# A change to a kernel

A Trainium2 kernel in raw Bass. Each change is traced through the code before it is run; then its result is given, and at the end why.

## The inputs

From the reference program:

~~~python
kernel_name = 'mk_perceiver_d2_seqx_r4_5b85a5'
~~~

The reference program's inputs, by name, type and shape:

~~~text
x: float32 [64, 64, 256]
ctx_1024: float32 [64, 256, 256]
mask_BxS2_ik0: int32 [64, 256]
L0_xattn_Wq: float32 [256, 256]
L0_xattn_bq: float32 [256]
L0_xattn_Wk: float32 [256, 256]
L0_xattn_bk: float32 [256]
L0_xattn_Wv: float32 [256, 256]
L0_xattn_bv: float32 [256]
L0_xattn_Wo: float32 [256, 256]
L0_xattn_bo: float32 [256]
L0_attn_context: float32 [2, 512, 192]
L0_attn_Wq: float32 [256, 1024]
L0_attn_Wk: float32 [192, 1024]
L0_attn_Wv: float32 [192, 1024]
L0_attn_Wout: float32 [1024, 256]
L0_attn_bout: float32 [256]
L0_ffn_ew: float32 [6, 3]
L0_ffn_act_w: float32 [6]
L0_ffn_We: float32 [20, 256, 256]
L0_ffn_be: float32 [20, 256]
L0_ffn_Wq: float32 [6, 256, 256]
L0_ffn_Wk: float32 [6, 256, 256]
L0_ffn_Wv: float32 [6, 256, 256]
L0_ffn_Wo: float32 [6, 256, 256]
L0_ffn_ln_g: float32 [256]
L0_ffn_ln_b: float32 [256]
L1_attn_A: float32 [16]
L1_attn_W_b: float32 [16, 256]
L1_attn_b_b: float32 [16]
L1_attn_W_c: float32 [256, 16]
L1_attn_b_c: float32 [256]
L1_attn_D: float32 [256]
L1_attn_W_t: float32 [1, 256]
L1_attn_b_t: float32 [1]
L1_attn_W_o: float32 [256, 256]
L1_attn_b_o: float32 [256]
L1_ffn_W_fc: float32 [1024, 256]
L1_ffn_b_fc: float32 [1024]
L1_ffn_A_fc: float32 [16, 256]
L1_ffn_B_fc: float32 [1024, 16]
L1_ffn_W_proj: float32 [256, 1024]
L1_ffn_b_proj: float32 [256]
L1_ffn_A_proj: float32 [16, 1024]
L1_ffn_B_proj: float32 [256, 16]
~~~

## The kernel

This version passes the check below. Parts that the changes do not touch are left out, as marked.

~~~python
from contextlib import ExitStack
import concourse.bass as bass
from concourse import mybir
F32 = mybir.dt.float32
I32 = mybir.dt.int32
ALU = mybir.AluOpType
ACT = mybir.ActivationFunctionType
AX = mybir.AxisListType
RMAX = bass.bass_isa.ReduceOp.max
P = 128
B, S, D = 64, 64, 256
TOK = B * S
CTX = 256
DH = D // P
BLK = 512
SUB = BLK // P
NBLK = TOK // BLK
# ... lines 18 to 23 stand in the diff
    for c in range(NODES):
        n_src = min(c + 1, PREV)
# ... lines 26 to 31 left out
class Memory:
    def __init__(self, nc, ctx, stage):
        self.nc, self.ctx, self.stage = nc, ctx, stage
        self.sems = []
    def sb(self, name, shape, dt=F32):
        return self.ctx.enter_context(self.nc.sbuf_tensor(f"{self.stage}_{name}", shape, dt))
    def ps(self, name, shape):
        return self.ctx.enter_context(self.nc.psum_tensor(f"{self.stage}_{name}", shape, F32))
    def sem(self, name):
        self.sems.append(self.nc.alloc_semaphore(f"{self.stage}_{name}"))
        return self.sems[-1]
# ... lines 43 to 61 left out
def keep_clock(pe, ident, bank, count):
    for _ in range(count):
        pe.transpose(bank[:, 0:P], ident[:, :], ident[:, :])
class BlockNorm:
    def __init__(self, mem, const, bank_pair, name="", eps="eps"):
        self.ident, self.mhalf, self.eps = const["ident"], const["mhalf"], const[eps]
        self.stats = mem.sb(name + "stats", [P, SUB, 6])
        self.cell = mem.sb(name + "cell", [P, 1])
        self.mean_var = mem.sb(name + "mean_var", [P, SUB, 2])
        self.var_eps = mem.sb(name + "var_eps", [P, SUB])
        self.rstd = mem.sb(name + "rstd", [P, SUB])
        self.xn = mem.sb(name + "xn", [P, SUB, D]) if bank_pair else None
        self.banks = bank_pair
        self.stats_ready = mem.sem(name + "stats_ready")
        self.var_ready = mem.sem(name + "var_ready")
        self.eps_added = mem.sem(name + "eps_added")
        self.rstd_ready = mem.sem(name + "rstd_ready")
        self.xn_ready = mem.sem(name + "xn_ready")
        self.turned = mem.sem(name + "turned")
        self.turn_copied = mem.sem(name + "turn_copied")
    def vector_stats(self, dve, n, x):
        for s in range(SUB):
            ins = dve.bn_stats(self.stats[:, s, :], x[:, s, :])
        ins.then_inc(self.stats_ready, 1)
        dve.wait_ge(self.stats_ready, n + 1)
        dve.memset(self.cell[:, :], 0.0)
        for s in range(SUB):
            ins = dve.bn_aggr(self.mean_var[:, s, :], self.stats[:, s, :])
        ins.then_inc(self.var_ready, 1)
    def gpsimd_rstd(self, pool, n):
        pool.wait_ge(self.var_ready, n + 1)
        pool.tensor_tensor(self.var_eps[:, :], self.mean_var[:, :, 1], self.eps[:, 0:SUB], ALU.add).then_inc(self.eps_added, 1)
        pool.wait_ge(self.eps_added, n + 1)
        pool.tensor_tensor(self.rstd[:, :], self.var_eps[:, :], self.mhalf[:, 0:SUB], ALU.pow).then_inc(self.rstd_ready, 1)
    def vector_apply(self, dve, n, x, has_last, xn=None):
        xn = self.xn if xn is None else xn
# ... lines 98 to 126 left out
class FfnWeights:
# ... lines 128 to 130 left out
    HI, LO = 0, 1
    NAMES = ("fc", "proj")
    def __init__(self, mem, const, W_fc, b_fc, A_fc, B_fc, W_proj, b_proj, A_proj, B_proj):
        F32R = mybir.dt.float32r
        self.ident = const["ident"]
        self.sources = (W_fc, b_fc, A_fc, B_fc, W_proj, b_proj, A_proj, B_proj)
        F, R = W_fc.shape[0], A_fc.shape[0]
        FT = F // P
        self.F, self.FT = F, FT
        self.x_all = mem.sb("x_all", [P, NBLK * SUB, D])
# ... lines 141 to 145 left out
        self.wT = {"fc": mem.sb("wT_fc", [P, DH, F]), "proj": mem.sb("wT_proj", [P, FT, D])}
# ... lines 147 to 152 left out
        self.scale = mem.sb("scale", [P, 2])
        self.inv_scale = mem.sb("inv_scale", [P, 2])
        self.w_split = {"fc": mem.sb("ws_fc", [P, 2, DH, F], F32R), "proj": mem.sb("ws_proj", [P, 2, FT, D], F32R)}
        self.w_loaded = {name: mem.sem(f"w_loaded_{name}") for name in self.NAMES}
# ... lines 157 to 179 left out
        FT, wq, wT = self.FT, self.wq, self.wT
# ... lines 181 to 191 left out
        wT, lora_a, lora_bT, w_split = self.wT, self.lora_a, self.lora_bT, self.w_split
# ... lines 193 to 300 left out
class WideFront:
    def __init__(self, mem, context, W_q, W_k, W_v, W_out, b_out):
        self.context, self.W_q, self.W_k, self.W_v, self.W_out, self.b_out = context, W_q, W_k, W_v, W_out, b_out
        F16 = mybir.dt.float16
        self.CP, self.CT, self.KEYS = context.shape
        self.CD = self.CP * self.CT
        KEYS = self.KEYS
        self.HEADS, self.DIM = W_q.shape[1] // P, P
        self.KB = KB = KEYS // P
        self.W_LOADS = 4 * 16
        self.x_all = mem.sb("x_all", [P, NBLK * SUB, D])
        self.out_bias = mem.sb("out_bias", [P, D])
        self.w_qo = mem.sb("w_qo", [P, 2, 2 * D])
        self.w_kv = mem.sb("w_kv", [self.CP, 2, 2, self.CT, self.DIM])
        self.parts = mem.sb("parts", [P, 2, 2, KEYS], F16)
        self.probT = mem.sb("probT", [P, 2, 2, 2, 2, KB, P], F16)
        self.c_sb = self.parts[0:self.CP, :, :, :].rearrange("p x a k -> p (x a k)").bitcast(F32).rearrange("p (t k) -> p t k", t=self.CT)
        self.w_v_all = self.probT[0:self.CP, 0, 0].rearrange("p s a k q -> p (s a k q)").bitcast(F32).rearrange("p (t i) -> p t i", t=self.CT)
        self.w_k_all = self.probT[0:self.CP, 0, 1].rearrange("p s a k q -> p (s a k q)").bitcast(F32).rearrange("p (t i) -> p t i", t=self.CT)
# ... lines 320 to 331 stand in the diff
            sp.dma_start(self.w_kv[:, par, at, :, :], w[:, col].rearrange("(t p) i -> p t i", p=self.CP)).then_inc(self.w_loaded[par], 16)
        sp.dma_start(self.w_qo[:, par, 0:D].rearrange("p (t i) -> p t i", i=self.DIM),
                     self.W_q[:, col].rearrange("(t p) i -> p t i", p=P)).then_inc(self.w_loaded[par], 16)
        sp.dma_start(self.w_qo[:, par, D:2 * D], self.W_out[col, :]).then_inc(self.w_loaded[par], 16)
    def load(self, sp):
        sp.dma_start(self.c_sb, self.context).then_inc(self.c_loaded, 16)
# ... lines 338 to 340 left out
        sp.dma_start(self.out_bias[:, :], self.b_out.partition_broadcast(P)).then_inc(self.bias_loaded, 16)
        self.weights(sp, 0, 1)
    def clear_top(self, dve):
        dve.memset(self.top[:, :], 0.0).then_inc(self.top_set, 1)
    def find_top(self, dve, m):
        dve.wait_ge(self.top_set, 1)
        if m == 0:
            dve.wait_ge(self.c_loaded, 16)
        else:
# ... lines 350 to 355 stand in the diff
        self.sources = (ew, act_w, W_pairs, b_columns)
        MAT = W_pairs.shape[2] // 2
# ... lines 358 to 363 left out
        self.w_loaded = mem.sem("w_loaded")
# ... lines 365 to 372 left out
def stage_masked_attention(nc, mem, const, front, common, x_in, ctx_in, mask_in, W_turned, b_columns, b_o):
    HEADS, DIM = 16, 16
    HALF_HEADS = P // DIM
    PAIRS = HEADS // 2
    KT = CTX // P
    UNITS = TOK // P
    STEPS = PAIRS
    PER_BATCH = STEPS // 2
    ROW, ROWS = 4, 2 * DIM
# ... lines 382 to 384 left out
    HI, LO = 0, 1
    PASSES = ((HI, HI), (HI, LO), (LO, HI))
    F32R = mybir.dt.float32r
    ident, mhalf = const["ident"], const["mhalf"]
    x_all = front.x_all
    score = [mem.ps(f"score{i}", [P, 512]) for i in range(ROW)]
# ... lines 391 to 403 stand in the diff
    mean_var = mem.sb("mean_var", [P, 2])
    var_eps = mem.sb("var_eps", [P, 1])
    rstd = mem.sb("rstd", [P, 1])
    xn = mem.sb("xn", [P, D])
    xnT = mem.sb("xnT", [P, DH, P])
    w_kv = mem.sb("w_kv", [P, 2, 2, DH, D], F32R)
# ... lines 410 to 414 left out
    prob = common[:, 0:2 * PAIRS * CTX].rearrange("p (b r c) -> p b r c", b=2, r=PAIRS)
# ... lines 416 to 418 left out
    probT = common[:, 2 * PAIRS * CTX:].rearrange("p (t i k q) -> p t i k q", t=STEPS, i=2, k=KT)
    parity = mem.sb("parity", [P, 2])
    oT = mem.sb("oT", [P, 2, DH, P])
    w_loaded = mem.sem("w_loaded")
# ... lines 423 to 429 left out
    stats_ready = mem.sem("stats_ready")
    var_ready = mem.sem("var_ready")
# ... lines 432 to 434 left out
    xn_ready = mem.sem("xn_ready")
# ... lines 436 to 438 left out
    ctx_split = mem.sem("ctx_split")
# ... lines 440 to 447 left out
    v_copied = mem.sem("v_copied")
# ... lines 449 to 461 left out
    y_ready = mem.sem("y_ready")
    block = mem.block()
    W_LOADS = 3
    Q, K, V, O = range(4)
# ... lines 466 to 505 left out
    def _(pool):
# ... lines 507 to 515 left out
            pool.tensor_tensor(var_eps[:, :], mean_var[:, 1:2], const["eps"][:, 0:1], ALU.add).then_inc(eps_added, 1)
            pool.wait_ge(eps_added, u + 1)
            pool.tensor_tensor(rstd[:, :], var_eps[:, :], mhalf[:, 0:1], ALU.pow).then_inc(rstd_ready, 1)
        def normalise(u, k):
            if positive(u):
                pool.wait_ge(in_turned, u)
            pool.wait_ge(rstd_ready, u + 1)
            pool.tensor_tensor(xn[:, :], x_of(u), mean_var[:, 0:1].to_broadcast([P, D]), ALU.subtract).then_inc(centred, 1)
            pool.wait_ge(centred, u + 1)
            pool.tensor_tensor(xn[:, :], xn[:, :], rstd[:, :].to_broadcast([P, D]), ALU.mult).then_inc(xn_ready, 1)
# ... lines 526 to 539 left out
        def body(u, k, first, last):
# ... lines 541 to 551 left out
            if not last and has_second(u):
                inverse_std(u + 2)
                normalise(u + 2, k)
# ... lines 555 to 560 stand in the diff
        pool.wait_ge(prep_step, 1)
        for part in (HI, LO):
            spread(0, 0, part)
        pool.wait_ge(w_loaded, 16 * W_LOADS)
        inverse_std(1)
        normalise(1, 1)
# ... lines 567 to 570 left out
    def _(pe):
        keep_clock(pe, ident, score[0], 24)
        pe.wait_ge(w_loaded, 16 * W_LOADS)
# ... lines 574 to 655 left out
        def body(u, k, first, last):
# ... lines 657 to 659 left out
                attend_batch(u - 1, 1 - k, 1)
# ... lines 661 to 667 stand in the diff
            turn_probs(u, 3)
# ... lines 669 to 706 left out
    def _(act):
# ... lines 708 to 720 left out
        def copy_q(v_):
# ... lines 722 to 724 left out
            for oh in range(DH):
                ins = act.activation(qT[:, HI, oh].rearrange("p b q -> p (b q)"), ring[1][:, oh * P:(oh + 1) * P], ACT.Identity, bias=bias[:, Q, oh:oh + 1])
# ... lines 727 to 733 left out
        def exp(u, t):
            b, s = t // PER_BATCH, t % PER_BATCH
            act.wait_ge(min_found, u * STEPS + t + 1)
            for i in range(2):
                p = s * 2 + i
                ins = act.activation(prob[:, b, p, :], prob[:, b, p, :], ACT.Exp, bias=row_min[:, b, p:p + 1], scale=-1.0,
# ... lines 740 to 746 left out
        def body(u, k, first, last):
# ... lines 748 to 759 left out
            exp(u, 6)
# ... lines 761 to 767 stand in the diff
                copy_v(u + 1, 1 - k, 0)
            copy_turned(u, 7)
            if not last:
                exp(u + 1, 2)
# ... lines 772 to 777 stand in the diff
        copy_k(0, 0, 0)
# ... lines 779 to 787 left out
    def _(dve):
# ... lines 789 to 824 left out
        def q_lo(v_):
            dve.wait_ge(q_hi, v_ + 1)
            for oh in range(DH):
                lo, hi = (qT[:, part, oh].rearrange("p b q -> p (b q)") for part in (LO, HI))
                ins = low_biased(lo, ring[1][:, oh * P:(oh + 1) * P], bias[:, Q, oh:oh + 1], hi)
# ... lines 830 to 846 left out
        def invert(u, t):
# ... lines 848 to 850 left out
            dve.reciprocal(inv_sum[:, b, two], row_sum[:, b, two]).then_inc(inv_ready, 1)
        def finish(u, k):
            dve.wait_ge(bias_added, u + 1)
            dve.wait_ge(y_mm, u + 2)
            dve.tensor_tensor(x_of(u), ring[0][:, 0:D], x_of(u), ALU.add).then_inc(y_ready, 1)
        def body(u, k, first, last):
            if not last:
                read_mask(u + 1, 1 - k)
            copy_turned(u, 0)
# ... lines 860 to 888 stand in the diff
            if not last:
                find_min(u + 1, 1 - k, 1)
                invert(u + 1, 0)
# ... lines 892 to 899 stand in the diff
        ln_stats(0, 0)
        dve.wait_ge(w_hi, 1)
        merge = "p n h o -> p n (h o)"
        low(w_kv[:, :, LO].rearrange(merge), wT[:, K:V + 1].rearrange(merge), w_kv[:, :, HI].rearrange(merge)).then_inc(w_lo, 1)
        ctx_lo(0, 0)
        read_mask(0, 0)
        dve.wait_ge(w_loaded, 16 * W_LOADS)
        dve.tensor_copy(oT[:, 0], bias[:, V, :].unsqueeze(2).to_broadcast([P, DH, P])).then_inc(prep_step, 1)
# ... lines 908 to 913 stand in the diff
        ln_stats(1, 1)
# ... lines 915 to 921 left out
        pick(UNITS - 1, 1, 1)
        finish(UNITS - 1, 1)
# ... lines 924 to 930 stand in the diff
    FIRST_QUERY, FIRST_SCORES = 2, (4, 5)
    W_LOADS = front.W_LOADS
    KV = 4
    HI, LO = 0, 1
    PASSES = ((HI, HI), (HI, LO), (LO, HI))
# ... lines 936 to 945 stand in the diff
    pv_ps = mem.ps("pv", [P, HALF])
    misc_ps = mem.ps("misc", [P, 512])
    pv_banks = (pv_ps, turn_ps[0][:, 0:HALF])
# ... lines 949 to 961 stand in the diff
    row_max = mem.sb("row_max", [P, 2])
# ... lines 963 to 995 stand in the diff
    bias_added = mem.sem("bias_added")
# ... lines 997 to 1008 left out
    inv_ready = mem.sem("inv_ready")
# ... lines 1010 to 1019 stand in the diff
    y_ready = mem.sem("y_ready")
# ... lines 1021 to 1052 left out
    def xn_of(n):
        return xn_front[:, n] if n < FRONT else xn_ahead
# ... lines 1055 to 1058 left out
    def first_bank(i):
        return score[:, i // 2, i % 2 * 512:(i % 2 + 1) * 512]
    @block.sync
    def _(sp):
# ... lines 1063 to 1084 left out
        def store(n):
            sp.wait_ge(y_added, n * 2 + ((HEADS - 1) * NBLK + 1) * 2)
            sp.dma_start(block_rows(x_out[n * BLK:(n + 1) * BLK, :]), x_all[:, n * SUB:(n + 1) * SUB, :]).then_inc(y_stored, 16)
        for h in range(HEADS):
            for n in range(NBLK):
                unit(h // 2, h % 2, n, n % 2, "close" if n == NBLK - 1 and h + 1 < HEADS else "mid")
        for n in (NBLK - 2, NBLK - 1):
            store(n)
# ... lines 1093 to 1113 stand in the diff
            if s >= 2:
                pool.wait_ge(turned[LO][s - 2], u * 16 + 16)
            elif not isinstance(u, int) or u >= 1:
                pool.wait_ge(turned[LO][s + 2], u * 16)
            pool.tensor_tensor(parts[:, s % 2, LO, :], prob[:, s % 2, :], parts[:, s % 2, HI, :], ALU.subtract).then_inc(part_lo, 1)
        for u in range(NBLK):
# ... lines 1120 to 1126 stand in the diff
                take_rest(u, s)
    @block.tensor
    def _(pe):
        def kv(par, i, bank):
            if i < 2:
                for j, (a, b) in enumerate(PASSES):
                    for c in range(CT):
                        mm = pe.matmul(bank, w_kv_split[:, par, a, 0, c, :], cT[:, b, c, i * 512:(i + 1) * 512],
                                       start=(j == 0 and c == 0), stop=(j == 2 and c == CT - 1))
            else:
                for k in range(KB // 2):
                    kb = (i - 2) * (KB // 2) + k
                    for j, (a, b) in enumerate(PASSES):
                        for c in range(CT):
                            mm = pe.matmul(bank[:, k * DIM:(k + 1) * DIM], cT[:, a, c, kb * P:(kb + 1) * P], w_kv_split[:, par, b, 1, c, :],
                                           start=(j == 0 and c == 0), stop=(j == 2 and c == CT - 1))
            mm.then_inc(kv_ready, 1)
# ... lines 1144 to 1180 left out
        def unit(pair, par, n, u_par, edge):
# ... lines 1182 to 1186 left out
            for s in range(SUB):
# ... lines 1188 to 1214 left out
                if edge in KV_AT and s < 2:
                    i = KV_AT[edge][s]
                    if s == 0:
                        pe.wait_ge(kv_w_lo, h * 2 + 4)
                        pe.wait_ge(y_added, u * 2 - 2)
                    pe.wait_ge(kv_lo, (h + 1) * KV + i)
                    kv(1 - par, i, misc_ps[:, :])
                if edge != "first" and s >= 2:
                    if edge in KV_AT and s == 2:
# ... lines 1224 to 1246 stand in the diff
        pe.wait_ge(kv_lo, KV)
        pe.wait_ge(q_lo, 1)
# ... lines 1249 to 1253 left out
        for hf in range(2):
            half = UNITS * 2 - 2 + hf
            pe.wait_ge(y_added, half)
            project_out(half, hf, 1)
    @block.scalar
    def _(act):
# ... lines 1260 to 1268 stand in the diff
        def query_hi(u, u_par):
# ... lines 1270 to 1282 stand in the diff
        def output_hi(half, hf):
            act.wait_ge(pv_ready, half + 3)
            act.activation(oT[:, hf, HI, :], pv_banks[hf][:, :], ACT.Copy, scale=v_up).then_inc(o_hi, 1)
# ... lines 1286 to 1301 left out
        def unit(pair, par, n, u_par, edge):
            h, u = head_and_unit(pair, par, n)
            g = u * SUB
            ahead = block_ahead(pair, par, n)
            for s in range(SUB):
# ... lines 1307 to 1320 left out
                if s == 0 and ahead is not None:
                    normalise(ahead)
                if edge != "first" and s == 1:
                    output_hi(u * 2 - 2, 0)
                if edge in KV_AT and s < 2:
                    i = KV_AT[edge][s]
# ... lines 1327 to 1349 stand in the diff
        take_leading(0, 0)
        walk(act, unit)
        for hf in range(2):
            output_hi(UNITS * 2 - 2 + hf, hf)
    @block.vector
    def _(dve):
        def low(dst, src, hi):
            return dve.tensor_tensor(dst, src, hi.bitcast(F32), ALU.subtract)
        def weights_lo(count, par):
            dve.wait_ge(w_hi, count)
# ... lines 1360 to 1370 stand in the diff
        def query_lo(u, u_par):
            dve.wait_ge(q_hi, u + 1)
            dve.scalar_tensor_tensor(qT[:, u_par, LO, :], query_ps[:, :], Q_DOWN, qT[:, u_par, HI, :], ALU.mult, ALU.subtract).then_inc(q_lo, 1)
# ... lines 1374 to 1377 left out
        def add_output(half, hf, n, u_par):
            dve.wait_ge(y_ready, half + 1)
            for s in range(hf * 2, hf * 2 + 2):
                x = x_all[:, rows(n * SUB + s, 1), :].rearrange("p s d -> p (s d)")
                ins = dve.scalar_tensor_tensor(x, misc_ps[:, s % 2 * D:(s % 2 + 1) * D], inv_sum[:, u_par, s:s + 1], x, ALU.mult, ALU.add)
            ins.then_inc(y_added, 1)
# ... lines 1384 to 1392 left out
        def unit(pair, par, n, u_par, edge):
# ... lines 1394 to 1396 left out
            ahead = block_ahead(pair, par, n)
            for s in range(SUB):
# ... lines 1399 to 1407 left out
                if s >= 2 and ahead is not None:
                    turned_lo(ahead, s - 2, query_ps)
                if s == 0 and edge != "last":
                    query_lo(u + 1, 1 - u_par)
# ... lines 1412 to 1423 stand in the diff
                    add_output(u * 2 - 1, 1, block_before, 1 - u_par)
# ... lines 1425 to 1427 left out
        def turned_lo(n, t, bank):
# ... lines 1429 to 1482 stand in the diff
        walk(dve, unit)
        for hf in range(2):
            output_lo(UNITS * 2 - 2 + hf, hf)
            add_output(UNITS * 2 - 2 + hf, hf, NBLK - 1, 1)
def stage_cell(nc, mem, const, front, x_in, W_own, ln_g, ln_b, x_out):
    HEADS = 8
    DIM = D // HEADS
    ROW = HEADS // DH
# ... lines 1491 to 1493 left out
    ident = const["ident"]
# ... lines 1495 to 1497 left out
    HI, LO = 0, 1
    PASSES = ((HI, HI), (HI, LO), (LO, HI))
    F32R = mybir.dt.float32r
    MAT = DH * D
    EDGE_AT, OUT_AT, FUSED_AT, SET = 0, MAT, 2 * MAT, 5 * MAT
    score = [mem.ps(f"score{i}", [P, 512]) for i in range(ROW)]
    ring = [mem.ps(f"ring{i}", [P, 512]) for i in range(2)]
# ... lines 1505 to 1519 left out
    xn = mem.sb("xn", [P, 2, SUB, D])
# ... lines 1521 to 1523 left out
    prob = front.common[:, 0:2 * ROW * BLK].rearrange("p (x r t) -> p x r t", x=2, r=ROW)
    probT = front.common[:, 2 * ROW * BLK:3 * ROW * BLK].rearrange("p (r t) -> p r t", r=ROW)
# ... lines 1526 to 1532 left out
    w_loaded, raw_loaded = front.w_loaded, front.raw_loaded
# ... lines 1534 to 1565 left out
    y_ready = mem.sem("y_ready")
    y_stored = [mem.sem(f"y_stored{i}") for i in range(2)]
    block = mem.block()
    W_LOADS = 3
    PAIRS = 3 * NODES
# ... lines 1571 to 1586 left out
    EARLY = ROW // 2
    RING_SLOT, RING_LAST, RING_END, RING_AHEAD = 6, 8, 6, 2 * DH + EARLY
    LATE_AT, EARLY_AT, Q_AT = 0, ROW - EARLY, ROW
# ... lines 1590 to 1645 left out
        for X in range(2):
# ... lines 1647 to 1684 left out
        def turn_input(blk, X, banks=score):
# ... lines 1686 to 1699 left out
        def project_k(c, X, halves=range(DH)):
# ... lines 1701 to 1868 left out
        def copy_input(proj, X, banks=score):
# ... lines 1870 to 1872 left out
        def copy_k(proj, c, halves=range(DH)):
# ... lines 1874 to 1980 left out
        for X in range(2):
# ... lines 1982 to 1984 left out
        def normalise(blk, X, turned):
            dve.wait_ge(x_loaded, (blk + 1) * 16)
            norm.vector_stats(dve, blk, x_ln)
            if turned is not None:
                dve.wait_ge(proj_ready, turned)
            norm.vector_apply(dve, blk, x_ln, False, xn[:, X])
        def low(dst, src, hi, bias=None):
# ... lines 1992 to 2025 left out
        def input_rest(blk, X, banks=score):
# ... lines 2027 to 2111 left out
def stage_context_attention(nc, mem, const, x_in, ctx_even, ctx_odd, x_out):
    PAIR = 2 * S
    UNITS = TOK // PAIR
    NBUF = 8
    KT = CTX // P
    ident, mhalf = const["ident"], const["mhalf"]
    x_sb = mem.sb("x", [P, NBUF, D])
    HALF = 2 * KT * D
    ctx_both = mem.sb("ctx", [P, NBUF // 2, 3 * HALF])
    stats = mem.sb("stats", [P, 2, 6])
    cell = mem.sb("cell", [P, 1])
    mean_var = mem.sb("mean_var", [P, NBUF, 2])
    var_eps = mem.sb("var_eps", [P, 2, 1])
    rstd = mem.sb("rstd", [P, NBUF, 1])
    xn = mem.sb("xn", [P, 2, D])
# ... lines 2127 to 2129 left out
    neg_max = mem.sb("neg_max", [P, 2])
    prob = mem.sb("prob", [P, 2, CTX])
    row_sum = mem.sb("row_sum", [P, 2])
    inv_sum = mem.sb("inv_sum", [P, 2])
    probT = mem.sb("probT", [P, 2, KT, P])
# ... lines 2135 to 2141 left out
    var_ready = mem.sem("var_ready")
    stats_ready = mem.sem("stats_ready")
    eps_added = mem.sem("eps_added")
    rstd_ready = mem.sem("rstd_ready")
    xn_ready = mem.sem("xn_ready")
# ... lines 2147 to 2157 left out
    y_ready = mem.sem("y_ready")
# ... lines 2159 to 2172 left out
        at = 0 if even(k) else HALF
# ... lines 2174 to 2204 left out
            pool.tensor_tensor(var_eps[:, k % 2, :], mean_var[:, k, 1:2], const["eps"][:, 0:1], ALU.add).then_inc(eps_added, 1)
# ... lines 2206 to 2367 left out
def stage_scan(nc, mem, const, ffn, x_in, A, W_b, b_b, W_c, b_c, D_skip, W_t, b_t, W_o, b_o):
# ... lines 2369 to 2371 left out
    EARLY = 4
    HI, LO = 0, 1
# ... lines 2374 to 2376 left out
    ident = const["ident"]
    bank = [mem.ps(f"bank{i}", [P, 512]) for i in range(8)]
# ... lines 2379 to 2396 left out
    x_all = ffn.x_all
# ... lines 2398 to 2404 left out
    w_loaded = mem.sem("w_loaded")
# ... lines 2406 to 2421 left out
    y_ready = mem.sem("y_ready")
# ... lines 2423 to 2588 left out
        def stats_of(n):
            if isinstance(n, int) and n < EARLY:
                dve.wait_ge(x_loaded[n], 16)
            else:
                dve.wait_ge(rest_loaded, 16)
            norm.vector_stats(dve, n, of_block(n))
# ... lines 2595 to 2653 left out
def stage_ffn(nc, mem, const, ffn, x_out):
    F, FT = ffn.F, ffn.FT
    HI, LO = 0, 1
    PASSES = ((HI, HI), (HI, LO), (LO, HI))
    F32R = mybir.dt.float32r
    bank = [mem.ps(f"bank{i}", [P, 512]) for i in range(8)]
    turn_banks, fc_banks, out_banks = bank[0:2], bank[2:6], bank[6:8]
    norm = BlockNorm(mem, const, turn_banks)
    x_all, w_split, fc_bias = ffn.x_all, ffn.w_split, ffn.fc_bias
# ... lines 2663 to 2671 left out
    y_ready = mem.sem("y_ready")
# ... lines 2673 to 2749 left out
        def normalise(n):
            norm.vector_stats(dve, n, of_block(n))
            norm.vector_apply(dve, n, of_block(n), not isinstance(n, int) or n > 0)
# ... lines 2753 to 2788 left out
        mem = Memory(nc, outer, "const")
        const = {"ident": mem.sb("ident", [P, P])} | {n: mem.sb(n, [P, 8]) for n in ("mhalf", "eps", "eps_cell")}
# ... lines 2791 to 2822 left out
    ctx = a.pop("ctx_1024").reshape(B // 2, 2, CTX // P, P, D).transpose(0, 3, 1, 2, 4).reshape(B // 2, P, -1)
# ... lines 2824 to 2852 left out
~~~

## The check

Each version is built for the chip and then run in the instruction-level simulator with its race detector on. The run must end, and the outputs must be finite and agree with the reference within bounds. A version can fail by a data race, a semaphore race, a deadlock, NaN or inf, wrong values, a read of memory that it has not written, or a refusal by the build. The simulator fills memory that was never written with NaN and refuses most reads of bytes that still belong to an earlier tile.

## Change 1, to the kernel above

~~~diff
--- before.py
+++ after.py
@@ -18,6 +18,7 @@
 LN_EPS = 1e-5
 CELL_EPS = 1e-6
 NODES, PREV = 6, 5
+WIDE_SHARP = 1.5
 def cell_edges():
     edge, source = [], []
     first_edge = 0
@@ -320,12 +321,47 @@
         self.w_q_all = self.probT[:, 1, 1].rearrange("p s a k q -> p (s a k q)").bitcast(F32).rearrange("p (t i) -> p t i", t=DH)
         self.top_row = self.probT[0:4, 1, 0].rearrange("p s a k q -> p (s a k q)").bitcast(F32)[:, 0:P]
         self.top = mem.sb("top", [P, 4])
+        self.cT_home = mem.sb("cT", [P, 2, self.CT, KEYS], F16)
+        self.prob = mem.sb("prob", [P, 2, KEYS])
+        self.w_split_home = mem.sb("w_split", [P, 4 * KEYS], F16)
+        self.cT = self.cT_home[0:self.CP]
+        halves = 8 * self.CT * self.DIM
+        self.w_kv_split = self.w_split_home[0:self.CP, 0:halves].rearrange("p (x a w t i) -> p x a w t i", x=2, a=2, w=2, t=self.CT)
+        self.w_q_split = self.w_split_home[:, halves:halves + 4 * D].rearrange("p (x a i) -> p x a i", x=2, a=2)
+        self.xn_front = self.prob[:, :, :].rearrange("p x (s d) -> p x s d", d=D)
+        self.stats = mem.sb("stats", [P, NBLK * SUB, 6])
+        self.mean_var = mem.sb("mean_var", [P, NBLK * SUB, 2])
+        self.var_eps = mem.sb("var_eps", [P, NBLK * SUB])
+        self.neg_mean = mem.sb("neg_mean", [P, NBLK * SUB])
+        self.rstd = mem.sb("rstd", [P, NBLK * SUB])
+        self.shift = mem.sb("shift", [P, NBLK * SUB])
+        self.all_top = mem.sb("all_top", [4, 1])
+        self.up = mem.sb("up", [P, 4])
+        self.down = mem.sb("down", [P, 4])
+        self.qk_up = mem.sb("qk_up", [P, 2])
+        self.s_up = mem.sb("s_up", [P, 2])
+        self.v_up = mem.sb("v_up", [P, 1])
         self.c_loaded = mem.sem("c_loaded")
         self.bias_loaded = mem.sem("bias_loaded")
         self.w_loaded = [mem.sem(f"w_loaded{i}") for i in range(2)]
         self.all_loaded = mem.sem("all_loaded")
         self.top_set = mem.sem("top_set")
         self.top_found = mem.sem("top_found")
+        self.top_turned = mem.sem("top_turned")
+        self.top_spread = mem.sem("top_spread")
+        self.top_shared = mem.sem("top_shared")
+        self.scale_step = mem.sem("scale_step")
+        self.c_hi = mem.sem("c_hi")
+        self.c_lo = mem.sem("c_lo")
+        self.kv_w_hi = mem.sem("kv_w_hi")
+        self.kv_w_lo = mem.sem("kv_w_lo")
+        self.stats_ready = mem.sem("stats_ready")
+        self.var_ready = mem.sem("var_ready")
+        self.var_step = mem.sem("var_step")
+        self.shift_ready = mem.sem("shift_ready")
+        self.xn_ready = mem.sem("xn_ready")
+    C_AT, V_AT, K_AT, Q_AT = (slice(m, m + 1) for m in range(4))
+    TOP = 2.0 ** 14
     def weights(self, sp, pair, par):
         col = rows((pair * 2 + par) * self.DIM, self.DIM)
         for at, w in ((0, self.W_k), (1, self.W_v)):
@@ -350,6 +386,71 @@
             dve.wait_ge(self.all_loaded, 48)
         of = (self.c_sb, self.w_v_all, self.w_k_all, self.w_q_all)[m]
         dve.tensor_reduce(self.top[0:of.shape[0], m:m + 1], of, AX.XY, ALU.max, apply_absolute_value=True).then_inc(self.top_found, 1)
+    def tensor_turn_top(self, pe, bank, ident):
+        pe.wait_ge(self.top_found, 4)
+        pe.transpose(bank[0:4, 0:P], self.top[:, :], ident[:, :]).then_inc(self.top_turned, 1)
+    def vector_spread_top(self, dve, bank):
+        dve.wait_ge(self.top_turned, 1)
+        dve.tensor_reduce(self.all_top[:, :], bank[0:4, 0:P], AX.X, ALU.max).then_inc(self.top_spread, 1)
+        dve.wait_ge(self.top_spread, 1)
+        dve.tensor_scalar(self.top_row[:, :], self.all_top[:, :].to_broadcast([4, P]), 1.0, None, ALU.mult).then_inc(self.top_spread, 1)
+    def tensor_share_top(self, pe, bank, ident):
+        pe.wait_ge(self.top_spread, 2)
+        pe.transpose(bank[:, P:P + 4], self.top_row[:, :], ident[0:4, 0:4]).then_inc(self.top_shared, 1)
+    def vector_scales(self, dve, bank):
+        dve.wait_ge(self.top_shared, 1)
+        dve.tensor_scalar(self.up[:, :], bank[:, P:P + 4], 1.0 / self.TOP, 1e-34, ALU.mult, ALU.max).then_inc(self.scale_step, 1)
+        dve.wait_ge(self.scale_step, 1)
+        dve.reciprocal(self.down[:, :], self.up[:, :]).then_inc(self.scale_step, 1)
+    def vector_rescales(self, dve, sharp):
+        up = self.up
+        dve.wait_ge(self.scale_step, 2)
+        dve.tensor_scalar(self.v_up[:, :], up[:, self.V_AT], up[:, self.C_AT], self.CD * self.TOP, ALU.mult, ALU.mult).then_inc(self.scale_step, 1)
+        dve.tensor_scalar(self.qk_up[:, 0:1], up[:, self.K_AT], up[:, self.C_AT], self.CD * self.TOP, ALU.mult, ALU.mult).then_inc(self.scale_step, 1)
+        dve.wait_ge(self.scale_step, 4)
+        dve.tensor_scalar(self.s_up[:, 0:1], self.qk_up[:, 0:1], up[:, self.Q_AT], sharp * D, ALU.mult, ALU.mult).then_inc(self.scale_step, 1)
+        dve.wait_ge(self.scale_step, 5)
+        dve.tensor_scalar(self.s_up[:, 1:2], self.s_up[:, 0:1], -1.0, None, ALU.mult).then_inc(self.scale_step, 1)
+    def scalar_context_hi(self, act):
+        act.wait_ge(self.c_loaded, 16)
+        act.wait_ge(self.scale_step, 2)
+        for c in range(self.CT):
+            act.activation(self.cT[:, 0, c, :], self.c_sb[:, c, :], ACT.Copy, scale=self.down[0:self.CP, self.C_AT]).then_inc(self.c_hi, 1)
+    def vector_context_lo(self, dve, c):
+        dve.wait_ge(self.c_hi, c + 1)
+        dve.scalar_tensor_tensor(self.cT[:, 1, c, :], self.c_sb[:, c, :], self.down[0:self.CP, self.C_AT], self.cT[:, 0, c, :],
+                                 ALU.mult, ALU.subtract).then_inc(self.c_lo, 1)
+    def scalar_kv_weights_hi(self, act, par):
+        for at, of in ((0, self.K_AT), (1, self.V_AT)):
+            act.activation(self.w_kv_split[:, par, 0, at], self.w_kv[:, par, at], ACT.Copy, scale=self.down[0:self.CP, of]).then_inc(self.kv_w_hi, 1)
+    def vector_kv_weights_lo(self, dve, count, par):
+        dve.wait_ge(self.kv_w_hi, count)
+        for at, of in ((0, self.K_AT), (1, self.V_AT)):
+            dve.scalar_tensor_tensor(self.w_kv_split[:, par, 1, at], self.w_kv[:, par, at], self.down[0:self.CP, of],
+                                     self.w_kv_split[:, par, 0, at], ALU.mult, ALU.subtract).then_inc(self.kv_w_lo, 1)
+    def vector_stats(self, dve, n):
+        for s in range(n * SUB, (n + 1) * SUB):
+            ins = dve.bn_stats(self.stats[:, s, :], self.x_all[:, s, :])
+        ins.then_inc(self.stats_ready, 1)
+        dve.wait_ge(self.stats_ready, n + 1)
+        for s in range(n * SUB, (n + 1) * SUB):
+            ins = dve.bn_aggr(self.mean_var[:, s, :], self.stats[:, s, :])
+        ins.then_inc(self.var_ready, 1)
+    def gpsimd_rstd(self, pool, n, const):
+        at = slice(n * SUB, (n + 1) * SUB)
+        pool.wait_ge(self.var_ready, n + 1)
+        pool.tensor_scalar(self.neg_mean[:, at], self.mean_var[:, at, 0], -1.0, None, ALU.mult).then_inc(self.var_step, 1)
+        pool.tensor_tensor(self.var_eps[:, at], self.mean_var[:, at, 1], const["eps"][:, 0:SUB], ALU.add).then_inc(self.var_step, 1)
+        pool.wait_ge(self.var_step, n * 3 + 2)
+        pool.tensor_tensor(self.rstd[:, at], self.var_eps[:, at], const["mhalf"][:, 0:SUB], ALU.pow).then_inc(self.var_step, 1)
+        pool.wait_ge(self.var_step, n * 3 + 3)
+        pool.tensor_tensor(self.shift[:, at], self.neg_mean[:, at], self.rstd[:, at], ALU.mult).then_inc(self.shift_ready, 1)
+    def scalar_normalise(self, act, n, xn):
+        act.wait_ge(self.shift_ready, n + 1)
+        for s in range(SUB):
+            at = n * SUB + s
+            ins = act.activation(xn[:, s, :], self.x_all[:, at, :], ACT.Identity, bias=self.shift[:, at:at + 1], scale=self.rstd[:, at:at + 1])
+        ins.then_inc(self.xn_ready, 1)
 class CellFront:
     RAW = 8
     def __init__(self, mem, ew, act_w, W_pairs, b_columns):
@@ -391,13 +492,14 @@
     turn = mem.ps("turn", [P, 512])
     heads = mem.ps("heads", [P, 512])
     ring = [mem.ps(f"ring{i}", [P, 512]) for i in range(2)]
-    wT = mem.sb("wT", [P, 4, DH, D])
+    spare = ring[1]
+    wT = front.w_split_home[:, :].bitcast(F32).rearrange("p (n h o) -> p n h o", n=4, h=DH)
     bias = mem.sb("bias", [P, 3, DH])
     out_bias = mem.sb("out_bias", [P, D])
     head_mask = mem.sb("head_mask", [P, HALF_HEADS])
-    ctx_sb = mem.sb("ctx", [P, 2, DH, 2 * CTX])
-    mask_sb = mem.sb("mask", [P, 2, 2 * CTX], I32)
-    shut = mem.sb("shut", [P, 2, 2, CTX])
+    ctx_sb = front.cT_home[:, :, :, :].rearrange("p a t k -> p (a t k)").bitcast(F32).rearrange("p (k h c) -> p k h c", k=2, h=DH)
+    mask_sb = front.prob[:, 0, :].bitcast(I32).rearrange("p (k c) -> p k c", k=2)
+    shut = front.prob[:, 1, :].rearrange("p (k b c) -> p k b c", k=2, b=2)
     stats = mem.sb("stats", [P, 6])
     cell = mem.sb("cell", [P, 1])
     score_cell = mem.sb("score_cell", [P, 1])
@@ -555,6 +657,8 @@
             if not last:
                 scale_probs(u + 1, 0)
             add_bias(u, k)
+            if last:
+                front.gpsimd_rstd(pool, 0, const)
         pool.wait_ge(pool_set, 3)
         inverse_std(0)
         normalise(0, 0)
@@ -661,7 +765,12 @@
             if not last:
                 project_q(nxt)
             turn_probs(u, 1)
+            if last:
+                pe.wait_ge(v_copied, UNITS * 2)
+                front.tensor_turn_top(pe, spare, ident)
             scores(u, k, 1)
+            if last:
+                front.tensor_share_top(pe, spare, ident)
             turn_probs(u, 2)
             if not last:
                 project_k(nxt, 0)
@@ -761,7 +870,13 @@
             if not last:
                 copy_k(u + 1, 1 - k, 1)
             exp(u, 7)
+            if last:
+                act.wait_ge(ctx_split, UNITS)
+                front.scalar_context_hi(act)
             copy_turned(u, 5)
+            if last:
+                act.wait_ge(front.w_loaded[0], front.W_LOADS)
+                front.scalar_kv_weights_hi(act, 0)
             if not last:
                 exp(u + 1, 0)
                 exp(u + 1, 1)
@@ -772,6 +887,8 @@
                 if has_second(u):
                     copy_x(u + 2)
                 copy_v(u + 1, 1 - k, 1)
+            else:
+                front.scalar_normalise(act, 0, front.xn_front[:, 0])
         split_ctx(0, 0)
         copy_x(0)
         copy_q(0)
@@ -860,29 +977,40 @@
             invert(u, 2)
             if not first:
                 pick(u - 1, 1 - k, 1)
-            if not last:
+            if last:
+                front.vector_spread_top(dve, spare)
+            else:
                 ctx_lo(u + 1, 1 - k)
             invert(u, 3)
             find_min(u, k, 4)
             if not last:
                 q_lo(u + 1)
             find_min(u, k, 5)
+            if last:
+                front.vector_scales(dve, spare)
             invert(u, 4)
             if not last and has_second(u):
                 ln_stats(u + 2, k)
             find_min(u, k, 6)
             find_min(u, k, 7)
             invert(u, 5)
-            if not last:
+            if last:
+                front.vector_rescales(dve, WIDE_SHARP * front.DIM ** -0.5)
+            else:
                 k_lo(u + 1, 1 - k, 0)
             copy_turned(u, 4)
             invert(u, 6)
             if not last:
                 k_lo(u + 1, 1 - k, 1)
             invert(u, 7)
+            if last:
+                dve.wait_ge(y_ready, SUB)
+                front.vector_stats(dve, 0)
             pick(u, k, 0)
             if not first:
                 finish(u - 1, 1 - k)
+            if last:
+                front.vector_context_lo(dve, 0)
             if not last:
                 find_min(u + 1, 1 - k, 0)
             copy_turned(u, 6)
@@ -892,8 +1020,11 @@
                 find_min(u + 1, 1 - k, 2)
                 find_min(u + 1, 1 - k, 3)
                 invert(u + 1, 1)
-            if isinstance(u, int):
-                front.find_top(dve, u if u <= 1 else u - UNITS + 4)
+            else:
+                front.vector_context_lo(dve, 1)
+                front.vector_kv_weights_lo(dve, 2, 0)
+            if isinstance(u, int) and not last:
+                front.find_top(dve, u + 1 if u <= 1 else 3)
         front.clear_top(dve)
         dve.wait_ge(pool_set, 3)
         dve.tensor_reduce(parity[:, :], head_mask[:, :].rearrange("p (r o) -> p o r", o=2), AX.X, ALU.add).then_inc(prep_step, 1)
@@ -908,6 +1039,7 @@
         q_lo(0)
         dve.wait_ge(y_mm, 1)
         dve.tensor_tensor(out_bias[:, :], heads[:, 0:D], out_bias[:, :], ALU.add).then_inc(prep_step, 1)
+        front.find_top(dve, 0)
         for oh in range(DH):
             k_lo(0, 0, oh)
         dve.wait_ge(w_loaded, 16 * W_LOADS)
@@ -924,7 +1056,6 @@
 def stage_wide_attention(nc, mem, const, front, cell_front, x_out):
     CD, KEYS, HEADS, DIM = front.CD, front.KEYS, front.HEADS, front.DIM
     KB, CP, CT = front.KB, front.CP, front.CT
-    SHARP = 1.5 * DIM ** -0.5
     HALF = BLK // 2
     UNITS = HEADS * NBLK
     FRONT = 2
@@ -936,10 +1067,9 @@
     F32R = mybir.dt.float32r
     F16 = mybir.dt.float16
     LIFT = 15 * 0.6931471805599453
-    TOP = 2.0 ** 14
     XN = 2.0 ** 10
     Q_DOWN = 1.0 / (XN * D)
-    KV_DOWN = 1.0 / (CD * TOP)
+    KV_DOWN = 1.0 / (CD * front.TOP)
     ident = const["ident"]
     score = mem.ps("score", [P, 2, KEYS])
     turn_ps = [mem.ps(f"turn{i}", [P, 512]) for i in range(2)]
@@ -949,13 +1079,12 @@
     query_ps = turn_ps[1]
     KV_AT = {"keys": {0: 0, 1: 1}, "close": {0: 2, 1: 3}}
     x_all, w_qo, w_kv, out_bias = front.x_all, front.w_qo, front.w_kv, front.out_bias
-    parts, probT, c_sb, top, top_row = front.parts, front.probT, front.c_sb, front.top, front.top_row
-    c_loaded, bias_loaded, w_loaded, top_found = front.c_loaded, front.bias_loaded, front.w_loaded, front.top_found
+    parts, probT, cT, prob = front.parts, front.probT, front.cT, front.prob
+    w_q_split, w_kv_split = front.w_q_split, front.w_kv_split
+    bias_loaded, w_loaded = front.bias_loaded, front.w_loaded
+    c_lo, kv_w_lo, xn_ready, scale_step = front.c_lo, front.kv_w_lo, front.xn_ready, front.scale_step
     xnT = mem.sb("xnT", [P, 2, DH, TOK], F16)
-    cT = mem.sb("cT", [CP, 2, CT, KEYS], F16)
-    w_q_split = mem.sb("w_q_split", [P, 2, 2, D], F16)
     w_o_split = mem.sb("w_o_split", [P, 2, 2, D], F32R)
-    w_kv_split = mem.sb("w_kv_split", [CP, 2, 2, 2, CT, DIM], F16)
     kT = mem.sb("kT", [P, 2, 2, KEYS], F16)
     v = mem.sb("v", [P, 2, 2, KB, DIM], F16)
     qT = mem.sb("qT", [P, 2, 2, BLK], F16)
@@ -963,33 +1092,11 @@
     neg_max = mem.sb("neg_max", [P, 2])
     row_sum = mem.sb("row_sum", [P, 2, SUB])
     inv_sum = mem.sb("inv_sum", [P, 2, SUB])
-    prob = mem.sb("prob", [P, 2, KEYS])
-    all_top = mem.sb("all_top", [4, 1])
-    up = mem.sb("up", [P, 4])
-    down = mem.sb("down", [P, 4])
-    qk_up = mem.sb("qk_up", [P, 2])
-    s_up = mem.sb("s_up", [P, 2])
-    v_up_col = mem.sb("v_up", [P, 1])
-    C_AT, V_AT, K_AT, Q_AT = (slice(m, m + 1) for m in range(4))
-    v_up = v_up_col[:, :]
+    down, s_up, v_up = front.down, front.s_up, front.v_up[:, :]
+    Q_AT = front.Q_AT
     oT = mem.sb("oT", [P, 2, 2, HALF], F32R)
-    xn_front = prob[:, :, :].rearrange("p x (s d) -> p x s d", d=D)
+    xn_front = front.xn_front
     xn_ahead = v[:, 1].rearrange("p a k d -> p (a k d)").bitcast(F32).rearrange("p (s d) -> p s d", d=D)
-    stats = mem.sb("stats", [P, NBLK * SUB, 6])
-    mean_var = mem.sb("mean_var", [P, NBLK * SUB, 2])
-    var_eps = mem.sb("var_eps", [P, NBLK * SUB])
-    neg_mean = mem.sb("neg_mean", [P, NBLK * SUB])
-    rstd = mem.sb("rstd", [P, NBLK * SUB])
-    shift = mem.sb("shift", [P, NBLK * SUB])
-    c_hi = mem.sem("c_hi")
-    c_lo = mem.sem("c_lo")
-    kv_w_hi = mem.sem("kv_w_hi")
-    kv_w_lo = mem.sem("kv_w_lo")
-    stats_ready = mem.sem("stats_ready")
-    var_ready = mem.sem("var_ready")
-    var_step = mem.sem("var_step")
-    shift_ready = mem.sem("shift_ready")
-    xn_ready = mem.sem("xn_ready")
     xn_turned = mem.sem("xn_turned")
     xn_hi = mem.sem("xn_hi")
     xn_lo = mem.sem("xn_lo")
@@ -1010,10 +1117,6 @@
     part_hi = mem.sem("part_hi")
     part_lo = mem.sem("part_lo")
     turned = [[mem.sem(f"turned{part}{s}") for s in range(SUB)] for part in range(2)]
-    top_turned = mem.sem("top_turned")
-    top_spread = mem.sem("top_spread")
-    top_shared = mem.sem("top_shared")
-    scale_step = mem.sem("scale_step")
     pv_ready = mem.sem("pv_ready")
     o_hi = mem.sem("o_hi")
     o_lo = mem.sem("o_lo")
@@ -1093,21 +1196,12 @@
         sp.wait_ge(y_stored, 16 * NBLK)
     @block.gpsimd
     def _(pool):
-        def rstd_of(n):
-            at = slice(n * SUB, (n + 1) * SUB)
-            pool.wait_ge(var_ready, n + 1)
-            pool.tensor_scalar(neg_mean[:, at], mean_var[:, at, 0], -1.0, None, ALU.mult).then_inc(var_step, 1)
-            pool.tensor_tensor(var_eps[:, at], mean_var[:, at, 1], const["eps"][:, 0:SUB], ALU.add).then_inc(var_step, 1)
-            pool.wait_ge(var_step, n * 3 + 2)
-            pool.tensor_tensor(rstd[:, at], var_eps[:, at], const["mhalf"][:, 0:SUB], ALU.pow).then_inc(var_step, 1)
-            pool.wait_ge(var_step, n * 3 + 3)
-            pool.tensor_tensor(shift[:, at], neg_mean[:, at], rstd[:, at], ALU.mult).then_inc(shift_ready, 1)
         def add_bias(n):
             pool.wait_ge(xn_ready, n + 1)
             x = x_all[:, n * SUB:(n + 1) * SUB, :]
             pool.tensor_tensor(x, x, out_bias[:, :].unsqueeze(1).to_broadcast([P, SUB, D]), ALU.add).then_inc(bias_added, 1)
-        for n in range(FRONT + 1):
-            rstd_of(n)
+        for n in range(1, FRONT + 1):
+            front.gpsimd_rstd(pool, n, const)
         pool.wait_ge(bias_loaded, 16)
         def take_rest(u, s):
             pool.wait_ge(part_hi, u * SUB + s + 1)
@@ -1120,7 +1214,7 @@
             for s in range(SUB):
                 take_rest(u, s)
             if u + FRONT + 1 < NBLK:
-                rstd_of(u + FRONT + 1)
+                front.gpsimd_rstd(pool, u + FRONT + 1, const)
             add_bias(u)
         with pool.Fori(NBLK, UNITS) as u:
             for s in range(SUB):
@@ -1224,23 +1318,18 @@
                         pe.wait_ge(kv_lo, (h + 1) * KV + KV_AT[edge][1] + 1)
                     pe.wait_ge(y_added, u * 2 - 4 + s)
                     project_out(u * 2 - 4 + s, s - 2, before)
-        pe.wait_ge(top_found, 4)
-        pe.transpose(misc_ps[0:4, 0:P], top[:, :], ident[:, :]).then_inc(top_turned, 1)
-        keep_clock(pe, ident, pv_ps, 24)
-        pe.wait_ge(top_spread, 2)
-        pe.transpose(misc_ps[:, P:P + 4], top_row[:, :], ident[0:4, 0:4]).then_inc(top_shared, 1)
         pe.wait_ge(xn_ready, 1)
         for t in range(DH):
             turn_half(0, t, turn_ps[t])
-        keep_clock(pe, ident, pv_ps, 8)
         pe.wait_ge(c_lo, CT)
         pe.wait_ge(kv_w_lo, 2)
-        for i in range(KV):
+        for i in range(KV - 1):
             kv(0, i, first_bank(i))
         pe.wait_ge(xn_ready, 2)
         for t in range(DH):
             pe.wait_ge(xn_lo, t + 1)
             turn_half(1, t, turn_ps[t])
+        kv(0, KV - 1, first_bank(KV - 1))
         pe.wait_ge(xn_lo, FRONT * DH)
         pe.wait_ge(w_lo, 2)
         query(0, 0)
@@ -1260,9 +1349,6 @@
         def weights_hi(head, par):
             act.activation(w_q_split[:, par, HI, :], w_qo[:, par, 0:D], ACT.Copy, scale=down[:, Q_AT]).then_inc(w_hi, 1)
             act.activation(w_o_split[:, par, HI, :], w_qo[:, par, D:2 * D], ACT.Copy).then_inc(w_hi, 1)
-        def kv_weights_hi(par):
-            for at, of in ((0, K_AT), (1, V_AT)):
-                act.activation(w_kv_split[:, par, HI, at], w_kv[:, par, at], ACT.Copy, scale=down[0:CP, of]).then_inc(kv_w_hi, 1)
         def kv_hi_part(par, i, bank, count):
             act.wait_ge(kv_ready, count)
             act.activation(kv_dst(par, i, HI), bank, ACT.Copy, scale=KV_DOWN).then_inc(kv_hi, 1)
@@ -1270,13 +1356,9 @@
             act.wait_ge(q_ready, u + 1)
             act.activation(qT[:, u_par, HI, :], query_ps[:, :], ACT.Copy, scale=Q_DOWN).then_inc(q_hi, 1)
         def normalise(n):
-            act.wait_ge(shift_ready, n + 1)
             if n > FRONT:
                 act.wait_ge(xn_turned, n * DH)
-            for s in range(SUB):
-                at = n * SUB + s
-                ins = act.activation(xn_of(n)[:, s, :], x_all[:, at, :], ACT.Identity, bias=shift[:, at:at + 1], scale=rstd[:, at:at + 1])
-            ins.then_inc(xn_ready, 1)
+            front.scalar_normalise(act, n, xn_of(n))
         def turned_hi(n, t, bank):
             act.wait_ge(xn_turned, n * DH + t + 1)
             act.activation(xnT[:, HI, t, n * BLK:(n + 1) * BLK], bank[:, :], ACT.Copy, scale=XN).then_inc(xn_hi, 1)
@@ -1327,23 +1409,19 @@
                     kv_hi_part(1 - par, i, misc_ps[:, :], (h + 1) * KV + i + 1)
                 if edge == "split" and s == 1:
                     act.wait_ge(w_loaded[1 - par], (pair + par + 1) * W_LOADS)
-                    kv_weights_hi(1 - par)
+                    front.scalar_kv_weights_hi(act, 1 - par)
                 if edge == "keys" and s == 2:
                     weights_hi(h + 1, 1 - par)
-        normalise(0)
-        act.wait_ge(scale_step, 2)
-        for c in range(CT):
-            act.activation(cT[:, HI, c, :], c_sb[:, c, :], ACT.Copy, scale=down[0:CP, C_AT]).then_inc(c_hi, 1)
-        act.wait_ge(w_loaded[0], W_LOADS)
-        kv_weights_hi(0)
         for t in range(DH):
             turned_hi(0, t, turn_ps[t])
+        weights_hi(0, 0)
+        kv_hi_part(0, 0, first_bank(0), 1)
         normalise(1)
-        weights_hi(0, 0)
-        for i in range(KV):
+        for i in range(1, KV - 1):
             kv_hi_part(0, i, first_bank(i), i + 1)
         for t in range(DH):
             turned_hi(1, t, turn_ps[t])
+        kv_hi_part(0, KV - 1, first_bank(KV - 1), KV)
         act.wait_ge(scale_step, 6)
         query_hi(0, 0)
         exp(0, 0, 0)
@@ -1360,11 +1438,6 @@
             dve.scalar_tensor_tensor(w_q_split[:, par, LO, :], w_qo[:, par, 0:D], down[:, Q_AT], w_q_split[:, par, HI, :],
                                      ALU.mult, ALU.subtract).then_inc(w_lo, 1)
             low(w_o_split[:, par, LO, :], w_qo[:, par, D:2 * D], w_o_split[:, par, HI, :]).then_inc(w_lo, 1)
-        def kv_weights_lo(count, par):
-            dve.wait_ge(kv_w_hi, count)
-            for at, of in ((0, K_AT), (1, V_AT)):
-                dve.scalar_tensor_tensor(w_kv_split[:, par, LO, at], w_kv[:, par, at], down[0:CP, of], w_kv_split[:, par, HI, at],
-                                         ALU.mult, ALU.subtract).then_inc(kv_w_lo, 1)
         def kv_lo_part(par, i, bank, count):
             dve.wait_ge(kv_hi, count)
             dve.scalar_tensor_tensor(kv_dst(par, i, LO), bank, KV_DOWN, kv_dst(par, i, HI), ALU.mult, ALU.subtract).then_inc(kv_lo, 1)
@@ -1412,12 +1485,12 @@
                 if edge != "first" and s == 1:
                     output_lo(u * 2 - 2, 0)
                 if s == 1 and ahead is not None and ahead + 1 < NBLK:
-                    stats_of(ahead + 1)
+                    front.vector_stats(dve, ahead + 1)
                 if edge in KV_AT and s < 2:
                     i = KV_AT[edge][s]
                     kv_lo_part(1 - par, i, misc_ps[:, :], (h + 1) * KV + i + 1)
                 if edge == "split" and s == 1:
-                    kv_weights_lo(h * 2 + 4, 1 - par)
+                    front.vector_kv_weights_lo(dve, h * 2 + 4, 1 - par)
                 if edge == "keys" and s == 2:
                     weights_lo(h * 2 + 4, 1 - par)
                 if edge != "first" and s == 3:
@@ -1429,54 +1502,18 @@
             dve.wait_ge(xn_hi, n * DH + t + 1)
             block = slice(n * BLK, (n + 1) * BLK)
             dve.scalar_tensor_tensor(xnT[:, LO, t, block], bank[:, :], XN, xnT[:, HI, t, block], ALU.mult, ALU.subtract).then_inc(xn_lo, 1)
-        def stats_of(n):
-            for s in range(n * SUB, (n + 1) * SUB):
-                ins = dve.bn_stats(stats[:, s, :], x_all[:, s, :])
-            ins.then_inc(stats_ready, 1)
-            dve.wait_ge(stats_ready, n + 1)
-            for s in range(n * SUB, (n + 1) * SUB):
-                ins = dve.bn_aggr(mean_var[:, s, :], stats[:, s, :])
-            ins.then_inc(var_ready, 1)
-        def spread_top():
-            dve.wait_ge(top_turned, 1)
-            dve.tensor_reduce(all_top[:, :], misc_ps[0:4, 0:P], AX.X, ALU.max).then_inc(top_spread, 1)
-            dve.wait_ge(top_spread, 1)
-            dve.tensor_scalar(top_row[:, :], all_top[:, :].to_broadcast([4, P]), 1.0, None, ALU.mult).then_inc(top_spread, 1)
-        def find_scales():
-            dve.wait_ge(top_shared, 1)
-            dve.tensor_scalar(up[:, :], misc_ps[:, P:P + 4], 1.0 / TOP, 1e-34, ALU.mult, ALU.max).then_inc(scale_step, 1)
-            dve.wait_ge(scale_step, 1)
-            dve.reciprocal(down[:, :], up[:, :]).then_inc(scale_step, 1)
-            dve.wait_ge(scale_step, 2)
-        def find_rescales():
-            dve.tensor_scalar(v_up, up[:, V_AT], up[:, C_AT], CD * TOP, ALU.mult, ALU.mult).then_inc(scale_step, 1)
-            dve.tensor_scalar(qk_up[:, 0:1], up[:, K_AT], up[:, C_AT], CD * TOP, ALU.mult, ALU.mult).then_inc(scale_step, 1)
-            dve.wait_ge(scale_step, 4)
-            dve.tensor_scalar(s_up[:, 0:1], qk_up[:, 0:1], up[:, Q_AT], SHARP * D, ALU.mult, ALU.mult).then_inc(scale_step, 1)
-            dve.wait_ge(scale_step, 5)
-            dve.tensor_scalar(s_up[:, 1:2], s_up[:, 0:1], -1.0, None, ALU.mult).then_inc(scale_step, 1)
-            dve.wait_ge(scale_step, 6)
-        def context_lo(c):
-            dve.wait_ge(c_hi, c + 1)
-            dve.scalar_tensor_tensor(cT[:, LO, c, :], c_sb[:, c, :], down[0:CP, C_AT], cT[:, HI, c, :], ALU.mult, ALU.subtract).then_inc(c_lo, 1)
-        dve.memset(qk_up[:, :], 0.0).then_inc(pv_ready, 2)
-        stats_of(0)
-        spread_top()
-        stats_of(1)
-        find_scales()
-        for c in range(CT):
-            context_lo(c)
-        kv_weights_lo(2, 0)
+        dve.memset(neg_max[:, :], 0.0).then_inc(pv_ready, 2)
+        front.vector_stats(dve, 1)
         for t in range(DH):
             turned_lo(0, t, turn_ps[t])
-        find_rescales()
         weights_lo(2, 0)
-        for i in range(KV):
+        for i in range(KV - 1):
             kv_lo_part(0, i, first_bank(i), i + 1)
         for t in range(DH):
             turned_lo(1, t, turn_ps[t])
-        stats_of(FRONT)
+        kv_lo_part(0, KV - 1, first_bank(KV - 1), KV)
         query_lo(0, 0)
+        front.vector_stats(dve, FRONT)
         for s in range(2):
             find_max(s, s)
         invert_sum(0, 0, 0)
~~~

### Trace

1. Hunks in order.
 - `WIDE_SHARP` replaces `SHARP`.
 - `WideFront` gains `cT_home`, `prob`, `w_split_home`, the stats and scale columns and 13 semaphores, plus methods moved from the wide stage.
 - Masked stage: `spare = ring[1]`; `wT`, `ctx_sb`, `mask_sb`, `shut` become views of the front buffers.
 - Pool: `gpsimd_rstd(pool, 0, const)` in the last unit.
 - PE: two transposes into `spare` in the last unit.
 - ACT: context hi, K/V weight hi and block-0 normalise in the last unit.
 - DVE: spread, scales, rescales, stats(0), context lo and weight lo; `find_top` moves one place earlier.
 - Wide stage: declarations dropped, prologue shortened, `kv(0, 3)` moved behind block 1's turns, `neg_max` memset instead of `qk_up`.

2. Shapes. `kv` uses two 512-column halves, so KEYS is 1024. `cT_home` holds 2*CT*1024 halves; with CT = 2 that is 2048 fp32, equal to 2*2*512 for `ctx_sb`. `w_split_home` holds 4096 halves = 2048 fp32 = 4*2*256 for `wT`. `prob[:, 0]` is 1024 = 2*512 for the mask; `prob[:, 1]` is 2*2*256 for `shut`. In the wide views, `halves` = 8*2*128 = 2048, and 2048+1024 = 3072 fits 4096. All legal.

3. Space. The masked stage loses 8192+8192+4096+4096 bytes and the front gains 3*8192, so it is level but for small columns. The wide stage gains 8192-(2048+4096) = 2048 bytes. The totals cannot be formed from the printed lines.

4. Does `w_kv_split` par 0 destroy a live `wT`? Its x = 0 part is halves 0:1024, fp32 0:512, which is `wT[:, Q]` only. Q's last use is `project_q(31)`, issued in unit 30. ACT's `copy_q(31)` reads that product from `ring[1]` before ACT reaches the unit-31 write; DVE's `q_lo` waits `q_hi`. `wT[:, O]` lies at halves 3072:4096, which no split view covers. Closed.

5. Does `cT` overwrite `ctx_sb` early? ACT runs `act.wait_ge(ctx_split, UNITS)` first. DVE's `ctx_lo(31)` is issued in unit 30, and ACT has also passed `exp(31, 7)`, whose `min_found` increment follows it on DVE. The Trainium skill gives VectorE as strict FIFO, and the increment is attached to the later instruction. Context loads after unit 31 have no unit to serve. Closed even without the hidden increment line.

6. Does `xn_front[:, 0]` overwrite a mask in use? It is `prob[:, 0]`, the `mask_sb` bytes. `read_mask(31)` is in DVE's unit 30. ACT's write waits `shift_ready` 1, from the pool after `var_ready` 1, from DVE's `vector_stats(0)` in unit 31. `shut`, still needed by `find_min(31, 7)`, is `prob[:, 1]`, next written by `normalise(1)` in the next stage. Closed.

7. Is block 0 of x final? UNITS = 32, one column of `x_all` per unit. `dve.wait_ge(y_ready, SUB)` asks for 4, so `finish(0..3)` is done. ACT's read is ordered through the DVE-pool chain. Pool's `add_bias(31)` touches column 31. Closed.

8. `find_top`. Old calls at u = 0, 1, 30, 31 gave m = 0..3. New: 0 in the prologue, then 1, 2, 3 at u = 0, 1, 30. `top_found` reaches 4 before PE's wait. The prologue call waits `c_loaded`; the SP position of `front.load` is left out, so it cannot be tested.

9. `ring[1]` on PE: is anyone still reading it? `pe.wait_ge(v_copied, UNITS * 2)` = 64: `copy_v` runs twice per unit, 32 units. `q_lo(31)` and ACT's Q copy precede the K and V projections that reuse resources, and `scores(31, k, 0)` needs their results. `finish` reads `ring[0]`. Then PE writes columns 0:128, DVE reduces after `top_turned`, PE writes 128:132 after `top_spread` 2, and DVE reads after `top_shared`. Each handover of the bank is waited on, so no collision appears. The `v_copied` increments themselves are left out.

10. Cycle search in unit 31. DVE reaches `vector_spread_top` after `invert(31, 2)`, which needs `exp(31, 2)`, issued by ACT in unit 30. PE reaches the turn after `turn_probs(31, 1)`. PE's share follows `scores(31, k, 1)`, needing first-batch minima only, found in unit 30. DVE's `find_min` 4 and 5 come before `vector_scales`. ACT's context hi needs `scale_step` 2, set before `find_min(7)`. DVE's `context_lo(0)` needs ACT past `exp(7)`. `kv_weights_lo` needs ACT past `copy_turned(31, 5)`, which does not need DVE's later work. ACT's normalise waits on pool, which waits on DVE stats already issued. No cycle.

11. `scalar_kv_weights_hi` waits `w_loaded[0]` 64 inside the masked stage. Was par 0 loaded by then? `load` shows `self.weights(sp, 0, 1)`; the par 0 call must be in hidden lines. Three DMAs make `all_loaded` 48; a two-line loop plus one weights call would fit lines 338 to 340. Not decidable, though loading par 1 before par 0 would be odd.

12. Semaphore counts across stages. `scale_step`: up 1, down 2, v_up and qk_up 4, s_up 5, 6; ACT in the wide stage waits 6. `var_step` for n = 1 waits 5: three from n = 0 plus two. `stats_ready` n+1 continues at 2. `kv_w_hi` 2 and `c_lo` 2 are met before the wide stage.

13. Wide prologue. PE: block 0 turns, kv 0..2, block 1 turns after `xn_ready` 2 and `xn_lo` 1, 2, then kv 3, query. ACT: turned_hi(0), weights, kv_hi 0, normalise(1), kv_hi 1, 2, turned_hi(1), kv_hi 3. DVE: stats(1), turned_lo(0), weights_lo, kv_lo 0..2, turned_lo(1), kv_lo 3, query_lo, stats(2). `kv_ready` orders match i. Pool's `rstd(2)` waits for stats(2), after `query_lo`, which needs no pool work after `rstd(1)`. No cycle. `turn_ps` is refilled only after `xn_lo`; `query(0, 0)` waits `xn_lo` 4.

14. `neg_max` memset raises `pv_ready` by 2 as the old one did, first on DVE and long before the maxima. Removed local names (`top`, `c_loaded`, `KV_DOWN`'s `TOP`) have no remaining printed use. The dropped `keep_clock` calls wrote only scratch into `pv_ps`. `weights_hi(0, 0)` relies on ACT's earlier `w_loaded[0]` and `scale_step` waits, which stand.

15. Weighing: no fault is found on the printed lines. The riskiest new access is ACT's `cT` write over `ctx_sb`, closed by `act.wait_ge(ctx_split, UNITS)` and the FIFO order of step 5. Remaining doubt is over hidden load order, hidden increments and space. The forecast is a pass.

Verdict before the run: it passes the check (chance of passing: 80 in 100).

### Result

The version passed the check. It also gave the right result on a Trainium2 chip.

## Why change 1 passed

A near version failed with a data race:

~~~text
PsumBankConflict: PSUM bank conflict (core 0): PE WRITE(mask_heads) and the earlier DVE READ(mask_heads) both use PSUM bank 5, partitions 0-31, and nothing orders them: the earlier instruction is DVE instruction #1866 and engine PE is only synchronized with DVE instructions through #1864.
[cut]
~~~

From that version to this one:

~~~diff
--- before.py
+++ after.py
@@ -493,5 +493,5 @@
     heads = mem.ps("heads", [P, 512])
     ring = [mem.ps(f"ring{i}", [P, 512]) for i in range(2)]
-    spare = heads[:, 2 * P:4 * P]
+    spare = ring[1]
     wT = front.w_split_home[:, :].bitcast(F32).rearrange("p (n h o) -> p n h o", n=4, h=DH)
     bias = mem.sb("bias", [P, 3, DH])
@@ -767,4 +767,5 @@
             turn_probs(u, 1)
             if last:
+                pe.wait_ge(v_copied, UNITS * 2)
                 front.tensor_turn_top(pe, spare, ident)
             scores(u, k, 1)
~~~

The easiest place to break was the PSUM scratch that the last masked unit now uses for the four maxima. `spare = ring[1]` gives PE and DVE a bank that also carries that stage's projections, and `pe.wait_ge(v_copied, UNITS * 2)` stands before `front.tensor_turn_top(pe, spare, ident)`. With UNITS = 32 the wait asks for 64. By its name and count it covers every V copy; the increments are in lines left out.

The near version put `spare` in `heads[:, 2 * P:4 * P]` with no such wait. Its message reports a PE write to `mask_heads` while an earlier DVE read of the same bank, partitions 0-31, was unordered: PE was synchronized with DVE only through #1864, and the read is #1866. Taking other columns of `heads` did not help, because the conflict is judged by bank. The PSUM page states the same rule for the chip: two engines on one bank and quadrant collide even at disjoint columns.

The PE write is likely one of the two new transposes and the DVE read likely one of `heads` or `spare`; the message names no code lines. After the move, the handovers inside the scratch are waited on through `top_turned`, `top_spread` and `top_shared`.

The trace in hindsight. The forecast was right. Step 9 decided it: it named `ring[1]`, quoted the `v_copied` wait of 64 and followed each handover of the bank. It rested on left-out `v_copied` increments, and its ordering of Q reads before the K and V projections is partly a guess.

Step 8 recounts correctly: the new call is `u + 1 if u <= 1 else 3`, under `not last`, so m = 1 and 2 at u = 0 and 1, and 3 at u = 30; with the prologue's m = 0 that makes the four increments that PE waits for.

The pass settles the doubts over load order in steps 8 and 11 and over space in step 3.

To carry over. When scratch work moves into a PSUM bank that a running stage still uses, check by bank and quadrant, not by columns, that the writing engine waits for the last access by every other engine.
